# A change to a kernel

A Trainium2 kernel in raw Bass. Each change is traced through the code before it is run; then its result is given, and at the end why.

## The inputs

From the reference program:

~~~python
kernel_name = 'mk_lm_tower_d1_tok_ids1024_r4_229b86'
~~~

The reference program's inputs, by name, type and shape:

~~~text
x: int32 [64, 256]
L0_tok_freq_real_w: float32 [50257, 32]
L0_tok_freq_imag_w: float32 [50257, 32]
L0_tok_mode_weights: float32 [32]
L0_tok_phase_offset: float32 [32]
L0_tok_fte_w: float32 [64, 256]
L0_tok_fte_b: float32 [256]
L0_tok_pos_phases: float32 [1024, 256]
L0_tok_afno_wr: float32 [8, 32, 32, 32]
L0_tok_afno_wi: float32 [8, 32, 32, 32]
L0_tok_ln1_g: float32 [256]
L0_tok_ln1_b: float32 [256]
L0_tok_mlp_w1: float32 [256, 1024]
L0_tok_mlp_b1: float32 [1024]
L0_tok_mlp_w2: float32 [1024, 256]
L0_tok_mlp_b2: float32 [256]
L0_tok_ln2_g: float32 [256]
L0_tok_ln2_b: float32 [256]
L0_attn_Wq: float32 [256, 256]
L0_attn_bq: float32 [256]
L0_attn_Wk: float32 [256, 256]
L0_attn_bk: float32 [256]
L0_attn_Wv: float32 [256, 256]
L0_attn_bv: float32 [256]
L0_attn_q_conv: float32 [256, 4]
L0_attn_k_conv: float32 [256, 4]
L0_attn_v_conv: float32 [256, 4]
L0_attn_Wa: float32 [256, 16]
L0_attn_ba: float32 [16]
L0_attn_Wb: float32 [256, 16]
L0_attn_bb: float32 [16]
L0_attn_Wg: float32 [256, 256]
L0_attn_bg: float32 [256]
L0_attn_gn_scale: float32 [256]
L0_attn_gn_bias: float32 [256]
L0_attn_Wo: float32 [256, 256]
L0_attn_bo: float32 [256]
L0_ffn_ternary_weight: int32 [256, 256]
L0_ffn_bias: float32 [256]
L0_ffn_act_scale: float32 []
~~~

## The kernel

This version passes the check below. Parts that the changes do not touch are left out, as marked.

~~~python
import math
from contextlib import ExitStack
import concourse.bass as bass
import numpy as np
from concourse import mybir
FP32 = mybir.dt.float32
BF16 = mybir.dt.bfloat16
FP16 = mybir.dt.float16
INT32 = mybir.dt.int32
ALU = mybir.AluOpType
ACT = mybir.ActivationFunctionType
AX = mybir.AxisListType
P = 128
SLOTS = 2
# ... lines 15 to 19 left out
def done(n):
    return n + 1 + HEAD_START
def stored_to(n):
    return 16 * (n + 1)
class Steps:
    def __init__(self, eng, sem):
        self.eng, self.sem, self.base, self.n = eng, sem, 0, 0
# ... lines 27 to 32 left out
def turns(eng, stages, items, unroll=SLOTS):
    most = max(lag for _, lag in stages)
    def turn(k, start):
        for stage, lag in stages:
            if not isinstance(k, int) or 0 <= k - lag < items:
                stage(k - lag, (start - lag) % unroll)
    rounds = (items - most) // unroll
    for k in range(most):
        turn(k, k)
    if rounds > 0:
        with eng.Fori(0, rounds) as i:
            for w in range(unroll):
                turn(i * unroll + most + w, most + w)
    for k in range(most + max(rounds, 0) * unroll, items + most):
        turn(k, k)
class Scope:
# ... lines 49 to 55 left out
    def sb(self, name, shape, dt=FP32):
        return self.ctx.enter_context(self.nc.sbuf_tensor(f"{self.tag}_{name}", shape, dt))
    def ps(self, name, shape, dt=FP32):
        return self.ctx.enter_context(self.nc.psum_tensor(f"{self.tag}_{name}", shape, dt))
    def sem(self, name):
        self.held.append(self.nc.alloc_semaphore(f"{self.tag}_{name}"))
        return self.held[-1]
    def sems(self, name, n=SLOTS):
        return [self.sem(f"{name}{i}") for i in range(n)]
def embed_and_transform(nc, d, dims, modes_sb, afno_sb):
    B, T, D, M = dims["B"], dims["T"], dims["D"], dims["M"]
    TH, H2, F = T // P, D // P, 2 * M
    FLY = 4
    CHUNKS = H2 * (M // MODES_AT_ONCE) // (B // FLY)
    with ExitStack() as ctx:
        s = Scope(nc, ctx, "emb")
        ids = s.sb("ids", [P, B * TH], INT32)
        ident = s.sb("ident", [P, P])
# ... lines 74 to 84 left out
        rows = s.sb("rows", [P, FLY, TH, F])
# ... lines 86 to 92 left out
        loaded = s.sem("loaded")
        ones_set = s.sem("ones_set")
# ... lines 95 to 103 left out
        projected = s.sem("projected")
# ... lines 105 to 110 left out
        with nc.Block() as block:
            @block.sync
            def _(sp):
# ... lines 114 to 127 left out
                def store(b, slot):
                    sp.wait_ge(placed, done(b))
                    sp.dma_start(d["residual"][bass.ds(b, 1)].rearrange("a p c n -> p (a c) n"), x[:, slot])\
                        .then_inc(stored[slot], 16)
# ... lines 132 to 225 left out
            def _(pe):
# ... lines 227 to 239 left out
                def project(b, slot):
                    pe.wait_ge(rows_copied, done(b))
                    pe.wait_ge(products, done(b - 2))
                    for c in range(TH):
                        last = nc.tensor.matmul(p_x[slot % 2][:, c * D:(c + 1) * D], rows_t[:, slot, c * P:(c + 1) * P],
                                                weights[:], start=True, stop=True)
                    last.then_inc(projected, 1)
# ... lines 247 to 256 left out
def mix_modes(nc, dims, modes_sb, afno_sb, mixed_sb):
    B, D, M = dims["B"], dims["D"], dims["M"]
    H2, G = D // P, MODES_AT_ONCE
    NG = M // G
    with ExitStack() as ctx:
# ... lines 262 to 267 left out
        with nc.Block() as block:
            @block.tensor
            def _(pe):
                for h in range(H2):
                    for i in range(NG // SLOTS):
                        for slot in range(SLOTS):
                            n = h * NG + i * SLOTS + slot
                            pe.wait_ge(shrunk, done(n - SLOTS))
                            for g in range(G):
                                out = p_mix[slot][:, g * 2 * B:(g + 1) * 2 * B]
                                for part in range(2):
                                    first = (i * SLOTS + slot) * (G * 3) + g * 3 + 1 - part
                                    parts = modes_sb[:, h, first:first + 2, :].rearrange("p c b -> p (c b)")
# ... lines 281 to 300 left out
def layers(nc, d, dims, mixed_sb):
    B, T, D, M, H = dims["B"], dims["T"], dims["D"], dims["M"], dims["H"]
    NH, TB = dims["NH"], dims["TB"]
    H2, NP, HK = D // P, B // 2, H // P
    NT = 2 * T // P
    W = 2 * T
    KC = dims["KC"]
    NQ = 3 * H2
# ... lines 309 to 313 left out
    with ExitStack() as ctx:
        s = Scope(nc, ctx, "lay")
        ident = s.sb("ident", [P, P])
        ident16 = s.sb("ident16", [P, P], FP16)
        idft = s.sb("idft", [P, T])
        rows = s.sb("rows", [P, 5, D])
# ... lines 320 to 328 left out
        ones = s.sb("ones", [2, P])
# ... lines 330 to 340 left out
        hid = s.sb("hid", [P, HK, W])
# ... lines 342 to 349 left out
        gate = s.sb("gate", [P, H2, W])
        ab = s.sb("ab", [2 * NH, W])
        norms = [{k: s.sb(f"{k}{n}", sh) for k, sh in (("stats", [P, NT, 6]), ("mv", [P, NT, 2]), ("vare", [P, NT]),
                                                      ("nmean", [P, NT]), ("rstd", [P, NT]), ("shift", [P, NT]))}
                 for n in range(3)]
        b_conv = HK + 4 * H2
        b_norm = b_conv + 3 * H2 * KC
        p_t = [s.ps(f"p_t{i}", [P, 2, 512], FP16) for i in range(2)]
# ... lines 358 to 364 left out
        loaded, set_up = s.sem("loaded"), s.sem("set_up")
# ... lines 366 to 372 left out
        stats_done = [s.sem(f"stats_done{n}") for n in range(3)]
        mv_ready = [s.sem(f"mv_ready{n}") for n in range(3)]
        vare_ready = [s.sem(f"vare_ready{n}") for n in range(3)]
        rstd_ready = [s.sem(f"rstd_ready{n}") for n in range(3)]
        shift_ready = [s.sem(f"shift_ready{n}") for n in range(3)]
# ... lines 378 to 389 left out
        n_loads = 10
        with nc.Block() as block:
            @block.sync
            def _(sp):
# ... lines 394 to 418 left out
                def store_qkv(i, slot):
                    for n in range(NQ):
                        kind, hf = n // H2, n % H2
                        sp.wait_ge(silu_done, done(i * NQ + n))
                        for bb in range(2):
                            dst = d["qkv"][kind, :, bass.ds(i * 2 + bb, 1), hf * P:(hf + 1) * P, :]
# ... lines 425 to 434 left out
            def _(pool):
# ... lines 436 to 455 left out
                def row(n):
                    return rows[:, n:n + 1, :].broadcast_to([P, NT, D])
# ... lines 458 to 477 left out
            def _(dve):
# ... lines 479 to 522 left out
                def row(n):
                    return rows[:, n:n + 1, :].broadcast_to([P, NT, D])
# ... lines 525 to 560 left out
                def convolve(i, numbers):
                    for n in numbers:
                        u = i * NQ + n
                        kind, hf = n // H2, n % H2
# ... lines 565 to 567 left out
                        for k in range(KC):
                            tap = KC - 1 - k
                            w = cols[:, b_conv + n * KC + tap:b_conv + n * KC + tap + 1]
                            src = pre[:, n, :, tap:tap + T]
# ... lines 572 to 606 left out
            def _(act):
# ... lines 608 to 640 left out
                def project_rest(i, slot):
# ... lines 642 to 644 left out
                    nc.scalar.activation(ab[:], p_proj[NQ][0:2 * NH, :], ACT.Identity, bias=bab[:],
                                         scale=scale_cols[0:2 * NH, 3, 1:2]).then_inc(ab_ready, 1)
                def take_gates(i, slot):
                    act.wait_ge(gate_stored, stored_to(i))
                    for hf in range(H2):
                        n = NQ + 1 + hf
                        act.wait_ge(proj_done, done(i * USES + n))
                        nc.scalar.activation(gate[:, hf], p_proj[n][:, :], ACT.Silu,
                                             bias=cols[:, HK + NQ + hf:HK + NQ + hf + 1], scale=proj_scale).then_inc(gate_ready, 1)
# ... lines 654 to 675 left out
            def _(pe):
                for sm in (mix_turned, inverted, x2_turned, up_done, down_done, xn_turned, proj_done):
                    pe.sem_inc(sm, HEAD_START)
                pe.wait_ge(loaded, 16 * n_loads)
# ... lines 680 to 686 left out
                nc.tensor.transpose(p_y[0][0:2, 0:P], maxes[:], ident[:]).then_inc(max_turned, 1)
                pe.wait_ge(diag_ready, 1)
                nc.tensor.matmul(p_y[1][:, 0:2], ones[:], diag[:], start=True, stop=True).then_inc(max_spread, 1)
# ... lines 690 to 751 left out
                def project(i, uses):
                    pe.wait_ge(xnt_ready, done(i))
                    for n in uses:
                        if 4 <= n < USES - 1:
                            pe.wait_ge(pre_ready, done(i * NQ + n - 4))
                        elif n == USES - 1:
                            pe.wait_ge(ab_ready, done(i))
                        out = p_proj[n][:, :] if n != NQ else p_proj[n][0:2 * NH, :]
                        for c in range(H2):
                            if n == NQ:
                                at, width = 4 * H2 * D + c * 2 * NH, 2 * NH
                            else:
                                m = n if n < NQ else n - 1
                                at, width = (m // H2 * H2 + c) * D + (m % H2) * P, P
                            for m, (of_w, of_x) in enumerate(HALVES):
                                last = nc.tensor.matmul(out, wp[:, of_w, at:at + width], xnt[:, c, of_x],
                                                        start=(c + m == 0), stop=(c == H2 - 1 and m == 2))
                        last.then_inc(proj_done, 1)
# ... lines 770 to 773 left out
                turns(pe, [(turn_modes, 0), (inverse, 0), (mlp_up, 1), (mlp_down_first, 1), (turn_xn, 2),
                           (mlp_down_rest, 1), (turn_x2, 0), (drained, 0), (project_first, 2), (summed, 1), (project_rest, 2)], NP)
def delta_scan(nc, d, dims):
    B, T, NH, TB, D = dims["B"], dims["T"], dims["NH"], dims["TB"], dims["D"]
    DH = D // NH
    G, NTB = B * NH // P, T // TB
# ... lines 780 to 785 left out
    with ExitStack() as ctx:
        s = Scope(nc, ctx, "scan")
        ident = s.sb("ident", [P, P])
# ... lines 789 to 806 left out
        scales = s.sb("scales", [P, 2, G])
        S = [s.ps(f"S{x}", [P, GC, DH, DH]) for x in range(2)]
        Sk = s.ps("Sk", [P, GC, DH, DH])
        p_o = [s.ps(f"p_o{i}", [P, 512]) for i in range(SLOTS)]
        loaded, cleared = s.sem("loaded"), s.sem("cleared")
        ab_loaded, logits_clipped, ab_opened, ab_mixed, ab_ready = (s.sem("ab_loaded"), s.sem("logits_clipped"), s.sem("ab_opened"),
                                                                s.sem("ab_mixed"), s.sem("ab_ready"))
        first_loaded, group_loaded = s.sems("first_loaded", G), s.sem("group_loaded")
# ... lines 815 to 822 left out
        decayed = [s.sem(f"decayed{x}") for x in range(2)]
        state = [s.sem(f"state{x}") for x in range(2)]
        by_q_ready = [s.sem(f"by_q_ready{x}") for x in range(2)]
        o_summed, o_ready, o_totalled = s.sem("o_summed"), s.sem("o_ready"), s.sem("o_totalled")
# ... lines 827 to 832 stand in the diff
            .rearrange("p (g t) -> p g t", g=G)
        early = Sq[:, 0].rearrange("p e t g d -> p (e t g d)")[:, 0:4 * G * 2 * TB]\
            .rearrange("p (n g k t) -> p n g k t", n=4, g=G, k=2)
        over_alpha = Sq[:, 1].rearrange("p e t g d -> p (e t g d)")[:, 0:G * T].rearrange("p (g t) -> p g t", g=G)
        def groups(x):
            return slice(x * GC, (x + 1) * GC)
        def over_d(kind, slot, gs, t):
            return qk[:, slot, kind, gs, :, bass.ds(t, 1)].broadcast_to([P, gs.stop - gs.start, DH, DH])
        def last_step(tb, sg, st, slot):
            if isinstance(sg, int) and sg * SEG + st == 0:
                return tb * TB - 1, 1 - slot, TB - 1
            return tb * TB + sg * SEG + st - 1, slot, sg * SEG + st - 1
        def tiles(eng, segment):
            def tile(tb, slot, before, after):
                segment(tb, 0, slot, before, after)
# ... lines 848 to 850 left out
            with eng.Fori(0, (NTB - 2) // SLOTS) as k:
                for w in range(SLOTS):
                    tile(k * SLOTS + 1 + w, (1 + w) % SLOTS, True, True)
            tile(NTB - 1, 1, True, False)
        def steady(n):
            return small[:, n]
        with nc.Block() as block:
# ... lines 858 to 864 stand in the diff
                sp.dma_start(ident[:], d["ident"]).then_inc(loaded, 16)
                def load_first(g):
                    for kind in range(3):
                        src = d["qkv"][kind, 0, g * (B // G):(g + 1) * (B // G)].rearrange("b (h e) t -> (b h) (e t)", h=NH)
                        dst = qk[:, 0, kind, g] if kind < 2 else v[:, 0, g]
                        sp.dma_start(dst.rearrange("p e t -> p (e t)"), src).then_inc(first_loaded[g], 16)
                def load_group(tb, g, slot):
                    sp.wait_ge(squared, done(tb * G + g - 1))
                    for kind in range(3):
# ... lines 874 to 906 stand in the diff
                    pool.sem_inc(sm, HEAD_START)
                pool.sem_inc(normed, G)
                pool.sem_inc(factored, G)
                for x in range(2):
# ... lines 911 to 914 left out
                def fold(p, levels):
                    pool.wait_ge(squared, done(p))
                    for level in levels:
                        rows = DH >> (level + 1)
                        to = squares[:, :, 0:rows] if rows > 1 else steady(0).rearrange("p k (a t) -> p k a t", a=1)
# ... lines 920 to 924 left out
                        ins.then_inc(summed if rows == 1 else folded, 1)
                def add_eps(p, root, norm):
                    pool.wait_ge(rooted, done(p))
                    pool.sem_inc(p_gate, 1)
                    nc.gpsimd.tensor_scalar(norm, root, 1e-6, 1.0, ALU.add, ALU.mult).then_inc(normed, 1)
# ... lines 930 to 945 left out
                def difference(x, n, t, slot):
                    pool.wait_ge(red[x], n + 1)
                    nc.gpsimd.tensor_tensor(u[x][:], v[:, slot, groups(x), :, bass.ds(t, 1)].rearrange("p g d a -> p g (d a)"),
                                            r[x][:], ALU.subtract).then_inc(u_ready[x], 1)
# ... lines 950 to 981 left out
                nc.gpsimd.tensor_tensor(scales[:, 0], tot[:, 5], half[:], ALU.pow).then_inc(t_step, 1)
            @block.scalar
            def _(act):
                for sm in (o_totalled, squared, rooted, inv_kept):
                    act.sem_inc(sm, HEAD_START)
# ... lines 987 to 1000 left out
                def keep_inv(p, g, slot, inv):
                    act.wait_ge(inverted, done(p))
                    nc.scalar.activation(inv_q[:, slot, bass.ds(g, 1)].rearrange("p a t -> p (a t)"), inv[:, 0], ACT.Copy).then_inc(inv_kept, 1)
# ... lines 1004 to 1048 left out
                nc.scalar.activation(inv_q[:, 0], early[:, 3, :, 0], ACT.Copy).then_inc(inv_kept, G)
# ... lines 1050 to 1053 left out
            def _(dve):
# ... lines 1055 to 1067 left out
                def reduce(x, n):
                    dve.wait_ge(prod[x], n + 1)
                    nc.vector.tensor_reduce(r[x][:], Sk[:].rearrange("p g e d -> p g d e"), AX.X, ALU.add).then_inc(red[x], 1)
# ... lines 1071 to 1075 left out
                def take_out(pair, t, slot, pair_slot):
                    dve.wait_ge(o_summed, done(pair))
                    dve.sem_inc(v_gate, 1)
                    nc.vector.tensor_tensor(o[:, slot, :, :, bass.ds(t, 2)],
                                            p_o[pair_slot][:, 0:2 * G * DH].rearrange("p (t g d) -> p g d t", t=2, g=G),
                                            inv_q[:, slot, :, bass.ds(t, 2)].rearrange("p g (a t) -> p g a t", a=1)
                                            .broadcast_to([P, G, DH, 2]), ALU.mult).then_inc(o_ready, 1)
                def segment(tb, sg, slot, before, after):
# ... lines 1084 to 1086 left out
                    for st in range(SEG):
                        n, t = tb * TB + sg * SEG + st, sg * SEG + st
                        for x in range(2):
# ... lines 1090 to 1093 left out
                            if before or st > 0:
                                m, m_slot, m_t = last_step(tb, sg, st, slot)
                                if isinstance(tb, int) and tb == 0 and opening and st == 1 and x == 0:
                                    dve.wait_ge(inv_kept, done(G - 1))
                                by_q(x, m, m_t, m_slot, (st - 1) % SEG // 2, (st - 1) % 2, tb * PAIRS + sg * 2 + (st - 1) // 2)
                            if before and x == 0 and st % 2 == 1:
                                if opening:
                                    take_out(pair - 2 + st // 2, TB - 4 + st - 1, 1 - slot, st // 2)
# ... lines 1102 to 1108 stand in the diff
                            if after and st == 2 and x == 1:
                                invert(p, steady(2), steady(3))
                for sm in (summed, inverted, o_ready, k_scaled):
                    dve.sem_inc(sm, HEAD_START)
# ... lines 1113 to 1116 left out
                for g in range(G):
                    if g == G // 2:
                        dve.wait_ge(ab_opened, 3)
                        nc.vector.scalar_tensor_tensor(out=over_alpha, in0=k_scale[:], scalar=1.0, in1=v_scale[:],
                                                       op0=ALU.add, op1=ALU.mult).then_inc(ab_mixed, 1)
# ... lines 1122 to 1125 left out
                    nc.vector.tensor_reduce(early[:, 0, g], o[:, :, g].rearrange("p k e t -> p k t e"), AX.X, ALU.add).then_inc(summed, 1)
                dve.wait_ge(rooted, done(G - 1))
                nc.vector.tensor_scalar(early[:, 2], early[:, 1], 1e-6, None, ALU.add).then_inc(first_step, 1)
# ... lines 1129 to 1132 left out
                nc.vector.tensor_tensor(first_factor, early[:, 3, :, 1], k_scale[:, :, 0:TB], ALU.mult).then_inc(first_step, 1)
# ... lines 1134 to 1144 left out
                dve.wait_ge(o_totalled, done(NTB * G - 1))
# ... lines 1146 to 1149 left out
                nc.vector.tensor_tensor(tot[:, 3], tot[:, 3], tot[:, 4], ALU.subtract).then_inc(var_ready, 1)
                dve.wait_ge(var_ready, 1)
                nc.vector.tensor_scalar(tot[:, 5], tot[:, 3], EPS, None, ALU.add).then_inc(t_step, 1)
# ... lines 1153 to 1155 left out
                nc.vector.tensor_scalar(scales[:, 1], tot[:, 4], -1.0, None, ALU.mult).then_inc(scales_ready, 1)
            @block.tensor
            def _(pe):
# ... lines 1159 to 1167 left out
                def add(x, n):
# ... lines 1169 to 1185 left out
                def two_steps(j, slot, has_last, has_second_last):
# ... lines 1187 to 1195 left out
                    add(1, j * 2 + 1)
# ... lines 1197 to 1200 left out
                with pe.Fori(0, T // 2 // SLOTS - 1) as k:
                    for slot in range(SLOTS):
                        two_steps(k * SLOTS + SLOTS + slot, slot, True, True)
                sum_quarter(T // 2 - 2, 0, 3)
# ... lines 1205 to 1307 stand in the diff
                    steps.at(i * 3)
                    vare, nmean, rstd, rq, shift = (st[k][:, slot] for k in ("vare", "nmean", "rstd", "rq", "shift"))
                    nc.gpsimd.tensor_scalar(vare, st["mv"][:, slot, :, 1], EPS, 1.0, ALU.add, ALU.mult)
                    steps(nc.gpsimd.tensor_scalar(nmean, st["mv"][:, slot, :, 0], -1.0, 0.0, ALU.mult, ALU.add))
# ... lines 1312 to 1363 stand in the diff
                    dve.sem_inc(v_gate, 1)
# ... lines 1365 to 1371 stand in the diff
                    nc.vector.tensor_scalar(rounded[:], xs[:, slot], ROUND, ROUND, ALU.add, ALU.subtract).then_inc(q_step, 1)
                    dve.wait_ge(q_step, i * 2 + 1)
                    nc.vector.tensor_tensor(same[:], rounded[:], rounded[:], ALU.is_equal)
# ... lines 1375 to 1452 stand in the diff
    tok = {k[len("L0_tok_"):]: np.asarray(v) for k, v in inputs.items() if k.startswith("L0_tok_")}
    V, M = tok["freq_real_w"].shape
    D = tok["fte_w"].shape[1]
    NBLK, bs = D // tok["afno_wr"].shape[2], tok["afno_wr"].shape[2]
    H2 = D // P
# ... lines 1458 to 1468 left out
    G = MODES_AT_ONCE
# ... lines 1470 to 1484 left out
    H = tok["mlp_w1"].shape[1]
    NH, KC = attn["Wa"].shape[1], attn["q_conv"].shape[1]
# ... lines 1487 to 1502 left out
    spread = np.zeros((NH, D), np.float32)
    for n in range(NH):
        spread[n, n * (D // NH):(n + 1) * (D // NH)] = 1.0
    out |= {
# ... lines 1507 to 1509 left out
        "rows2": np.broadcast_to(np.stack([attn["bo"], ffn["bias"]]), (P, 2, D)).copy(),
        "ternary": np.ascontiguousarray(ffn["ternary_weight"].T),
        "act_scale": np.broadcast_to(ffn["act_scale"], (P, 1)).copy(),
    }
    return out, dict(B=B, T=T, D=D, M=M, V=V, H=H, NH=NH, KC=KC, TB=32)
def scratch_shapes(dims):
    B, T, D, NH, TB = (dims[k] for k in ("B", "T", "D", "NH", "TB"))
    return {
        "residual": (B, P, T // P, D),
        "hidden": (B // 2, P, 2 * T // P, D),
# ... lines 1520 to 1526 stand in the diff
    B, D, M = dims["B"], dims["D"], dims["M"]
    d = dict(d)
    for name, shape in scratch_shapes(dims).items():
        d[name] = nc.dram_tensor(f"scratch_{name}", shape, FP32).ap()
# ... lines 1531 to 1541 left out
def kernel(**inputs):
    import concourse.bacc as bacc
    from concourse.bass_utils import run_bass_kernel_spmd
    arrays, dims = layout(inputs)
# ... lines 1546 to 1552 left out
~~~

## The check

Each version is built for the chip and then run in the instruction-level simulator with its race detector on. The run must end, and the outputs must be finite and agree with the reference within bounds. A version can fail by a data race, a semaphore race, a deadlock, NaN or inf, wrong values, a read of memory that it has not written, or a refusal by the build. The simulator fills memory that was never written with NaN and refuses most reads of bytes that still belong to an earlier tile.

## Change 1, to the kernel above

~~~diff
--- before.py
+++ after.py
@@ -827,6 +827,7 @@
         o_stored = s.sems("o_stored")
         LOWEST = -60.0
         ALPHA_MIN = 1.0 / (1.0 + math.exp(-LOWEST))
+        s_gate = s.sem("s_gate")
         a_gate, v_gate, e_gate, p_gate = s.sem("a_gate"), s.sem("v_gate"), s.sem("e_gate"), s.sem("p_gate")
         var_ready, t_step, scales_ready, scales_stored = s.sem("var_ready"), s.sem("t_step"), s.sem("scales_ready"), s.sem("scales_stored")
         first_factor = Sq[:, 0].rearrange("p e t g d -> p (e t g d)")[:, 4 * G * 2 * TB:4 * G * 2 * TB + G * TB]\
@@ -858,7 +859,7 @@
             @block.sync
             def _(sp):
                 for slot in range(SLOTS):
-                    sp.sem_inc(o_stored[slot], 16)
+                    sp.sem_inc(o_stored[slot], 16 * G)
                 for kind, to in ((0, alpha), (1, v_scale)):
                     sp.dma_start(to[:], d["ab"][kind].rearrange("(g b) h t -> (b h) g t", g=G)).then_inc(ab_loaded, 16)
                 sp.dma_start(half[:], d["half"][:, 0:G]).then_inc(loaded, 16)
@@ -874,33 +875,37 @@
                         src = d["qkv"][kind, bass.ds(tb, 1), bass.ds(g * (B // G), B // G)].rearrange("a b (h e) t -> (b h) (a e t)", h=NH)
                         dst = qk[:, slot, kind, bass.ds(g, 1)] if kind < 2 else v[:, slot, bass.ds(g, 1)]
                         sp.dma_start(dst.rearrange("p a e t -> p (a e t)"), src).then_inc(group_loaded, 16)
-                def store(tb, slot):
+                def store(tb, g, slot):
                     sp.wait_ge(o_ready, done(tb * PAIRS + PAIRS - 1))
-                    dst = d["o"][bass.ds(tb, 1)].rearrange("a (g b) (h e) t -> (b h) (a g) (e t)", g=G, h=NH)
-                    sp.dma_start(dst, o[:, slot].rearrange("p g e t -> p g (e t)")).then_inc(o_stored[slot], 16)
+                    sp.sem_inc(s_gate, 1)
+                    dst = d["o"][bass.ds(g * (B // G), B // G), :, bass.ds(tb * TB, TB)].rearrange("b (h e) t -> (b h) e t", h=NH)
+                    sp.dma_start(dst, o[:, slot, bass.ds(g, 1)].rearrange("p a e t -> p (a e) t")).then_inc(o_stored[slot], 16)
                 def tile(tb, slot, before):
                     if before:
                         for x in range(2):
                             sp.wait_ge(by_q_ready[x], done(tb * TB - 1))
                     load_group(tb + 1, 0, 1 - slot)
                     if before:
-                        store(tb - 1, 1 - slot)
+                        store(tb - 1, 0, 1 - slot)
                     with sp.Fori(1, G) as g:
                         load_group(tb + 1, g, 1 - slot)
+                        if before:
+                            store(tb - 1, g, 1 - slot)
                 for g in range(G):
                     load_first(g)
                 tile(0, 0, False)
                 with sp.Fori(0, (NTB - 2) // SLOTS) as k:
                     for w in range(SLOTS):
                         tile(k * SLOTS + 1 + w, (1 + w) % SLOTS, True)
-                store(NTB - 2, 0)
-                store(NTB - 1, 1)
+                for tb, slot in ((NTB - 2, 0), (NTB - 1, 1)):
+                    for g in range(G):
+                        store(tb, g, slot)
                 sp.wait_ge(scales_ready, 1)
                 for part in range(2):
                     sp.dma_start(d["scales"][part].rearrange("(g b) h -> (b h) g", g=G), scales[:, part], allow_slow_non_contiguous=True).then_inc(scales_stored, 16)
                 sp.wait_ge(scales_stored, 32)
                 for slot in range(SLOTS):
-                    sp.wait_ge(o_stored[slot], stored_to(NTB // SLOTS))
+                    sp.wait_ge(o_stored[slot], G * stored_to(NTB // SLOTS))
             @block.gpsimd
             def _(pool):
                 for sm in (normed, factored, v_scaled):
@@ -1102,7 +1107,7 @@
                                 else:
                                     if st == 1:
                                         dve.wait_ge(inv_kept, done(tb * G + G - 1))
-                                        dve.wait_ge(o_stored[slot], (tb - slot) * (16 // SLOTS) + 16)
+                                        dve.wait_ge(o_stored[slot], (tb - slot) * (16 * G // SLOTS) + 16 * G)
                                         if not isinstance(tb, int) or tb > 1:
                                             dve.wait_ge(o_totalled, done((tb - 1) * G - 1))
                                     take_out(pair - 2 + st // 2, sg * SEG - 4 + st - 1, slot, st // 2)
@@ -1205,103 +1210,104 @@
                 for quarter in range(QUARTERS):
                     sum_quarter(T // 2 - 1, 1, quarter)
 def finish(nc, d, dims):
-    B, T, NH, TB, D = dims["B"], dims["T"], dims["NH"], dims["TB"], dims["D"]
+    B, T, NH, D = dims["B"], dims["T"], dims["NH"], dims["D"]
     H2, NP, NT, W = D // P, B // 2, 2 * T // P, 2 * T
     QMAX = 127.0
-    FLY = 4
+    FLY, LONG = 4, 16
     with ExitStack() as ctx:
         s = Scope(nc, ctx, "fin")
         ident = s.sb("ident", [P, P])
         identb = s.sb("identb", [P, P], BF16)
+        ones = s.sb("ones", [P, P], BF16)
         spread = s.sb("spread", [NH, H2, P])
         sc = s.sb("sc", [NH, 2, B])
         gn = s.sb("gn", [P, 2, H2])
         gsc = s.sb("gsc", [P, 2, H2, B])
         wo = s.sb("wo", [P, H2, D])
         rows = s.sb("rows", [P, 2, D])
+        row_left = s.sb("row_left", [P, 2, D])
+        row_part = s.sb("row_part", [P, 2, D], BF16)
+        row_parts = s.sb("row_parts", [P, 2, D], BF16)
         tern = s.sb("tern", [P, H2, D], INT32)
         ternf = s.sb("ternf", [P, H2, D])
         rest = s.sb("rest", [P, H2, D])
         parts = s.sb("parts", [P, 3, H2, D], BF16)
         qs = s.sb("qs", [P, 4])
         half = s.sb("half", [P, NT])
-        o = s.sb("o", [P, FLY, H2, 2, T])
+        o = s.sb("o", [P, FLY, H2, W])
         gate = s.sb("gate", [P, FLY, H2, W])
-        hid = s.sb("hid", [P, FLY, NT, D])
-        o_n = s.sb("o_n", [P, FLY, H2, W])
-        y = s.sb("y", [P, FLY, H2, W])
-        h2r = s.sb("h2r", [P, FLY, NT, D])
-        h2 = s.sb("h2", [P, FLY, NT, D])
+        hid = s.sb("hid", [P, LONG, NT, D])
         xs = s.sb("xs", [P, FLY, NT, D])
         rounded = s.sb("rounded", [P, NT, D], BF16)
         clipped = s.sb("clipped", [P, NT, D], BF16)
         same = s.sb("same", [P, NT, D], BF16)
         xq = s.sb("xq", [P, FLY, NT, D], BF16)
         xqt = s.sb("xqt", [P, FLY, H2, W], BF16)
-        outs = s.sb("outs", [P, FLY, NT, D])
         st = {k: s.sb(k, [P, FLY, *sh]) for k, sh in (("stats", [NT, 6]), ("mv", [NT, 2]), ("vare", [NT]), ("nmean", [NT]),
                                                       ("rstd", [NT]), ("rq", [NT]), ("shift", [NT]))}
-        p_g = s.ps("p_g", [P, 512])
         p_o = [s.ps(f"p_o{i}", [P, 512]) for i in range(4)]
         p_f = [s.ps(f"p_f{i}", [P, 512]) for i in range(2)]
         p_t = s.ps("p_t", [P, H2, 512], BF16)
+        p_g = p_f[0]
         loaded, v_step, parts_ready, gsc_ready, spread_done = (s.sem("loaded"), s.sem("v_step"), s.sem("parts_ready"),
                                                                s.sem("gsc_ready"), s.sem("spread_done"))
-        in_loaded = s.sems("in_loaded", FLY)
-        hid_biased, h2_biased = s.sem("hid_biased"), s.sem("h2_biased")
+        ones_set, sc_loaded = s.sem("ones_set"), s.sem("sc_loaded")
+        in_loaded, hid_loaded = s.sems("in_loaded", FLY), s.sems("hid_loaded", LONG)
         o_normed, gated, projected, h2_ready = s.sem("o_normed"), s.sem("gated"), s.sem("projected"), s.sem("h2_ready")
         stats_done, mv_ready, p_step, shift_ready = s.sem("stats_done"), s.sem("mv_ready"), s.sem("p_step"), s.sem("shift_ready")
         xs_ready, q_step, xq_ready = s.sem("xs_ready"), s.sem("q_step"), s.sem("xq_ready")
         turned, xqt_ready, multiplied, out_ready = s.sem("turned"), s.sem("xqt_ready"), s.sem("multiplied"), s.sem("out_ready")
-        out_stored = s.sems("out_stored", FLY)
+        out_stored = s.sems("out_stored", LONG)
         v_gate, p_gate, a_gate, t_gate = s.sem("v_gate"), s.sem("p_gate"), s.sem("a_gate"), s.sem("t_gate")
-        n_loads = 9
+        n_loads = 8
         with nc.Block() as block:
             @block.sync
             def _(sp):
-                for slot in range(FLY):
-                    sp.sem_inc(out_stored[slot], 16)
-                sp.dma_start(ident[:], d["ident"]).then_inc(loaded, 16)
-                sp.dma_start(spread[:], d["spread"]).then_inc(loaded, 16)
-                sp.dma_start(sc[:], d["scales"].rearrange("k b h -> h k b"), allow_slow_non_contiguous=True).then_inc(loaded, 16)
-                sp.dma_start(gn[:], d["gn"]).then_inc(loaded, 16)
-                sp.dma_start(wo[:], d["wo"].rearrange("(c p) n -> p c n", p=P)).then_inc(loaded, 16)
-                sp.dma_start(rows[:], d["rows2"]).then_inc(loaded, 16)
                 sp.dma_start(tern[:], d["ternary"].rearrange("(c p) n -> p c n", p=P)).then_inc(loaded, 16)
                 sp.dma_start(qs[:, 0:1], d["act_scale"]).then_inc(loaded, 16)
+                sp.dma_start(ident[:], d["ident"]).then_inc(loaded, 16)
+                sp.dma_start(rows[:], d["rows2"]).then_inc(loaded, 16)
+                sp.dma_start(spread[:], d["spread"]).then_inc(loaded, 16)
+                sp.dma_start(gn[:], d["gn"]).then_inc(loaded, 16)
                 sp.dma_start(half[:], d["half"][:, 0:NT]).then_inc(loaded, 16)
-                def load(i, slot):
-                    sp.wait_ge(gated, done(i - FLY))
-                    sp.wait_ge(h2_ready, done(i - FLY))
+                sp.dma_start(wo[:], d["wo"].rearrange("(c p) n -> p c n", p=P)).then_inc(loaded, 16)
+                sp.dma_start(sc[:], d["scales"].rearrange("k b h -> h k b"), allow_slow_non_contiguous=True).then_inc(sc_loaded, 16)
+                def load(i, long):
+                    slot = long % FLY
+                    sp.wait_ge(projected, done(i - FLY))
+                    sp.sem_inc(t_gate, 1)
                     for hf in range(H2):
-                        for bb in range(2):
-                            src = d["o"][:, bass.ds(i * 2 + bb, 1), hf * P:(hf + 1) * P, :].rearrange("k a p t -> p (k a) t")
-                            sp.dma_start(o[:, slot, hf, bb].rearrange("p (k t) -> p k t", t=TB), src).then_inc(in_loaded[slot], 16)
+                        src = d["o"][bass.ds(i * 2, 2), hf * P:(hf + 1) * P, :].rearrange("b p t -> p b t")
+                        sp.dma_start(o[:, slot, hf].rearrange("p (b t) -> p b t", t=T), src).then_inc(in_loaded[slot], 16)
                     sp.dma_start(gate[:, slot], d["gate"][bass.ds(i, 1)].rearrange("a p c t -> p (a c) t")).then_inc(in_loaded[slot], 16)
-                    sp.dma_start(hid[:, slot], d["hidden"][bass.ds(i, 1)].rearrange("a p c n -> p (a c) n")).then_inc(in_loaded[slot], 16)
-                def store(i, slot):
+                    if not isinstance(i, int) or i >= LONG:
+                        sp.wait_ge(out_stored[long], (i - long) * (16 // LONG))
+                    sp.dma_start(hid[:, long], d["hidden"][bass.ds(i, 1)].rearrange("a p c n -> p (a c) n")).then_inc(hid_loaded[long], 16)
+                def store(i, long):
                     sp.wait_ge(out_ready, done(i))
-                    sp.dma_start(d["out"][bass.ds(i * 2, 2)].rearrange("b (c p) n -> p (b c) n", p=P), outs[:, slot])\
-                        .then_inc(out_stored[slot], 16)
-                turns(sp, [(load, 0), (store, 7)], NP, FLY)
-                for slot in range(FLY):
-                    sp.wait_ge(out_stored[slot], stored_to(NP // FLY))
-            IN = 16 * (2 * H2 + 2)
+                    sp.dma_start(d["out"][bass.ds(i * 2, 2)].rearrange("b (c p) n -> p (b c) n", p=P), hid[:, long])\
+                        .then_inc(out_stored[long], 16)
+                turns(sp, [(load, 0), (store, 10)], NP, LONG)
+                for long in range(LONG):
+                    sp.wait_ge(out_stored[long], 16 * (NP // LONG))
+            IN = 16 * (H2 + 1)
             def inputs(eng, i, slot):
                 eng.wait_ge(in_loaded[slot], (i - slot) * (IN // FLY) + IN)
-            def row(n):
-                return rows[:, n:n + 1, :].broadcast_to([P, NT, D])
             @block.gpsimd
             def _(pool):
-                for sm in (hid_biased, h2_biased, shift_ready):
+                for sm in (gated, shift_ready):
                     pool.sem_inc(sm, HEAD_START)
+                nc.gpsimd.memset(ones[:], 1.0).then_inc(ones_set, 1)
                 pool.wait_ge(loaded, 16 * n_loads)
                 pool.wait_ge(parts_ready, 1)
                 steps = Steps(pool, p_step)
-                def bias_hidden(i, slot):
+                def gate_outputs(i, long):
+                    slot = long % FLY
                     inputs(pool, i, slot)
-                    nc.gpsimd.tensor_tensor(hid[:, slot], hid[:, slot], row(0), ALU.add).then_inc(hid_biased, 1)
-                def scales(i, slot):
+                    pool.wait_ge(o_normed, done(i))
+                    nc.gpsimd.tensor_tensor(o[:, slot], o[:, slot], gate[:, slot], ALU.mult).then_inc(gated, 1)
+                def scales(i, long):
+                    slot = long % FLY
                     pool.wait_ge(mv_ready, done(i))
                     pool.wait_ge(xs_ready, done(i - FLY))
                     pool.sem_inc(p_gate, 1)
@@ -1312,52 +1318,55 @@
                     steps(nc.gpsimd.tensor_tensor(rstd, vare, half[:], ALU.pow))
                     steps(nc.gpsimd.tensor_tensor(rq, rstd, qs[:, 2:3].broadcast_to([P, NT]), ALU.mult))
                     nc.gpsimd.tensor_tensor(shift, nmean, rq, ALU.mult).then_inc(shift_ready, 1)
-                def bias_h2(i, slot):
-                    pool.wait_ge(h2_ready, done(i))
-                    pool.wait_ge(out_ready, done(i - FLY))
-                    nc.gpsimd.tensor_tensor(h2[:, slot], h2r[:, slot], row(1), ALU.add).then_inc(h2_biased, 1)
-                turns(pool, [(scales, 2), (bias_h2, 2), (bias_hidden, 0)], NP, FLY)
+                turns(pool, [(gate_outputs, 1), (scales, 4)], NP, LONG)
             @block.vector
             def _(dve):
-                for sm in (gated, h2_ready, stats_done, mv_ready, xq_ready, out_ready):
+                for sm in (h2_ready, stats_done, mv_ready, xq_ready, out_ready):
                     dve.sem_inc(sm, HEAD_START)
                 step = Steps(dve, v_step)
                 dve.wait_ge(loaded, 16 * n_loads)
                 step(nc.vector.tensor_scalar(qs[:, 1:2], qs[:, 0:1], 1e-5, None, ALU.max))
                 step(nc.vector.reciprocal(qs[:, 2:3], qs[:, 1:2]))
                 step(nc.vector.tensor_copy(identb[:], ident[:]))
-                step(nc.vector.tensor_copy(ternf[:], tern[:]))
-                step(nc.vector.tensor_scalar(ternf[:], ternf[:], -1.0, None, ALU.add))
-                for k in range(3):
-                    step(nc.vector.tensor_copy(parts[:, k], ternf[:]))
-                    step(nc.vector.tensor_copy(rest[:], parts[:, k]))
-                    step(nc.vector.tensor_tensor(ternf[:], ternf[:], rest[:], ALU.subtract))
+                dve.wait_ge(sc_loaded, 16)
                 dve.wait_ge(spread_done, 1)
                 for hf in range(H2):
                     v = p_g[:, hf * 2 * B:(hf + 1) * 2 * B].rearrange("p (k b) -> p k b", k=2)
                     step(nc.vector.tensor_scalar(gsc[:, 0, hf], v[:, 0], gn[:, 0, hf:hf + 1], None, ALU.mult))
                     step(nc.vector.tensor_scalar(gsc[:, 1, hf], v[:, 1], gn[:, 0, hf:hf + 1], gn[:, 1, hf:hf + 1], ALU.mult, ALU.add))
+                dve.sem_inc(gsc_ready, 1)
+                step(nc.vector.tensor_scalar(rows[:, 1], rows[:, 1], qs[:, 2:3], None, ALU.mult))
+                for k in range(3):
+                    step(nc.vector.tensor_copy(row_part[:], rows[:]))
+                    if k < 2:
+                        step(nc.vector.tensor_copy(row_left[:], row_part[:]))
+                        step(nc.vector.tensor_tensor(rows[:], rows[:], row_left[:], ALU.subtract))
+                    if k == 0:
+                        step(nc.vector.tensor_scalar(row_parts[:], row_part[:], ident[:, 0:1], None, ALU.mult))
+                    else:
+                        step(nc.vector.scalar_tensor_tensor(out=row_parts[:], in0=row_part[:], scalar=ident[:, k:k + 1],
+                                                            in1=row_parts[:], op0=ALU.mult, op1=ALU.add))
+                step(nc.vector.tensor_copy(ternf[:], tern[:]))
+                step(nc.vector.tensor_scalar(ternf[:], ternf[:], -1.0, None, ALU.add))
+                for k in range(3):
+                    step(nc.vector.tensor_copy(parts[:, k], ternf[:]))
+                    if k < 2:
+                        step(nc.vector.tensor_copy(rest[:], parts[:, k]))
+                        step(nc.vector.tensor_tensor(ternf[:], ternf[:], rest[:], ALU.subtract))
                 dve.sem_inc(parts_ready, 1)
-                def gate_outputs(i, slot):
-                    inputs(dve, i, slot)
-                    dve.wait_ge(o_normed, done(i))
-                    dve.wait_ge(projected, done(i - FLY))
-                    nc.vector.tensor_tensor(y[:, slot], o_n[:, slot], gate[:, slot], ALU.mult).then_inc(gated, 1)
-                def residual(i, slot):
+                def residual(i, long):
+                    slot = long % FLY
                     dve.wait_ge(projected, done(i))
-                    dve.wait_ge(hid_biased, done(i))
-                    dve.wait_ge(h2_biased, done(i - FLY))
-                    dve.wait_ge(xs_ready, done(i - FLY))
+                    dve.wait_ge(hid_loaded[long], (i - long) * (16 // LONG) + 16)
                     for bb in range(2):
                         js = slice(bb * NT // 2, (bb + 1) * NT // 2)
-                        last = nc.vector.tensor_tensor(h2r[:, slot, js],
-                                                       p_o[slot % 2 * 2 + bb][:, :].rearrange("p (c n) -> p c n", n=D),
-                                                       hid[:, slot, js], ALU.add)
+                        last = nc.vector.tensor_tensor(hid[:, long, js], p_o[slot % 2 * 2 + bb][:, :].rearrange("p (c n) -> p c n", n=D),
+                                                       hid[:, long, js], ALU.add)
                     last.then_inc(h2_ready, 1)
                     dve.wait_ge(h2_ready, done(i))
                     dve.wait_ge(mv_ready, done(i - FLY))
                     for j in range(NT):
-                        last = nc.vector.bn_stats(st["stats"][:, slot, j], h2r[:, slot, j])
+                        last = nc.vector.bn_stats(st["stats"][:, slot, j], hid[:, long, j])
                     last.then_inc(stats_done, 1)
                     dve.wait_ge(stats_done, done(i))
                     dve.wait_ge(shift_ready, done(i - FLY))
@@ -1365,7 +1374,8 @@
                     for j in range(NT):
                         last = nc.vector.bn_aggr(st["mv"][:, slot, j], st["stats"][:, slot, j])
                     last.then_inc(mv_ready, 1)
-                def quantise(i, slot):
+                def quantise(i, long):
+                    slot = long % FLY
                     dve.wait_ge(xs_ready, done(i))
                     dve.wait_ge(turned, done(i - FLY))
                     dve.wait_ge(xq_ready, done(i - 1))
@@ -1375,78 +1385,92 @@
                     nc.vector.tensor_scalar(clipped[:], rounded[:], -QMAX, QMAX, ALU.max, ALU.min).then_inc(q_step, 1)
                     dve.wait_ge(q_step, i * 2 + 2)
                     nc.vector.tensor_tensor(xq[:, slot], clipped[:], same[:], ALU.mult).then_inc(xq_ready, 1)
-                def output(i, slot):
+                def output(i, long):
                     dve.wait_ge(multiplied, done(i))
-                    dve.wait_ge(h2_biased, done(i))
-                    dve.wait_ge(out_stored[slot], (i - slot) * (16 // FLY) + 16)
                     for bb in range(2):
                         js = slice(bb * NT // 2, (bb + 1) * NT // 2)
-                        last = nc.vector.scalar_tensor_tensor(out=outs[:, slot, js], in0=p_f[bb][:, :].rearrange("p (c n) -> p c n", n=D),
-                                                              scalar=qs[:, 1:2], in1=h2[:, slot, js], op0=ALU.mult, op1=ALU.add)
+                        last = nc.vector.scalar_tensor_tensor(out=hid[:, long, js], in0=p_f[bb][:, :].rearrange("p (c n) -> p c n", n=D),
+                                                              scalar=qs[:, 1:2], in1=hid[:, long, js], op0=ALU.mult, op1=ALU.add)
                     last.then_inc(out_ready, 1)
-                turns(dve, [(gate_outputs, 1), (residual, 2), (quantise, 3), (output, 6)], NP, FLY)
+                turns(dve, [(output, 9), (residual, 3), (quantise, 6)], NP, LONG)
             @block.scalar
             def _(act):
                 for sm in (o_normed, xs_ready, xqt_ready):
                     act.sem_inc(sm, HEAD_START)
-                act.wait_ge(parts_ready, 1)
-                def norm_outputs(i, slot):
+                act.wait_ge(gsc_ready, 1)
+                def norm_outputs(i, long):
+                    slot = long % FLY
                     inputs(act, i, slot)
-                    act.wait_ge(gated, done(i - FLY))
                     act.sem_inc(a_gate, 1)
                     for hf in range(H2):
                         for bb in range(2):
-                            last = nc.scalar.activation(o_n[:, slot, hf, bb * T:(bb + 1) * T], o[:, slot, hf, bb], ACT.Identity,
+                            ts = slice(bb * T, (bb + 1) * T)
+                            last = nc.scalar.activation(o[:, slot, hf, ts], o[:, slot, hf, ts], ACT.Identity,
                                                         bias=gsc[:, 1, hf, bass.ds(i * 2 + bb, 1)],
                                                         scale=gsc[:, 0, hf, bass.ds(i * 2 + bb, 1)])
                     last.then_inc(o_normed, 1)
-                def scale_x(i, slot):
+                def scale_x(i, long):
+                    slot = long % FLY
                     act.wait_ge(shift_ready, done(i))
                     act.wait_ge(xq_ready, done(i - FLY))
                     for j in range(NT):
-                        last = nc.scalar.activation(xs[:, slot, j], h2r[:, slot, j], ACT.Identity,
+                        last = nc.scalar.activation(xs[:, slot, j], hid[:, long, j], ACT.Identity,
                                                     bias=st["shift"][:, slot, j:j + 1], scale=st["rq"][:, slot, j:j + 1])
                     last.then_inc(xs_ready, 1)
-                def copy_turned(i, slot):
+                def copy_turned(i, long):
                     act.wait_ge(turned, done(i))
                     act.wait_ge(multiplied, done(i - FLY))
-                    nc.scalar.activation(xqt[:, slot], p_t[:, :, :], ACT.Copy).then_inc(xqt_ready, 1)
-                turns(act, [(scale_x, 3), (norm_outputs, 0), (copy_turned, 4)], NP, FLY)
+                    nc.scalar.activation(xqt[:, long % FLY], p_t[:, :, :], ACT.Copy).then_inc(xqt_ready, 1)
+                turns(act, [(norm_outputs, 0), (scale_x, 5), (copy_turned, 7)], NP, LONG)
             @block.tensor
             def _(pe):
                 for sm in (projected, turned, multiplied):
                     pe.sem_inc(sm, HEAD_START)
                 pe.wait_ge(loaded, 16 * n_loads)
+                pe.wait_ge(sc_loaded, 16)
                 for hf in range(H2):
                     last = nc.tensor.matmul(p_g[:, hf * 2 * B:(hf + 1) * 2 * B], spread[:, hf],
                                             sc[:].rearrange("h k b -> h (k b)"), start=True, stop=True)
                 last.then_inc(spread_done, 1)
+                pe.wait_ge(ones_set, 1)
                 pe.wait_ge(parts_ready, 1)
-                def project(i, slot):
+                def bias(to, n):
+                    nc.tensor.matmul(to[:, :], ones[:], row_parts[:, n:n + 1].broadcast_to([P, 2, D]), start=True, stop=False,
+                                     skip_group_check=True)
+                def project(i, long):
+                    slot = long % FLY
                     pe.wait_ge(gated, done(i))
                     pe.wait_ge(h2_ready, done(i - 2))
-                    for j in range(NT):
-                        for hf in range(H2):
-                            last = nc.tensor.matmul(p_o[slot % 2 * 2 + j // 2][:, (j % 2) * D:(j % 2 + 1) * D],
-                                                    y[:, slot, hf, j * P:(j + 1) * P], wo[:, hf], start=(hf == 0), stop=(hf == H2 - 1))
+                    for bb in range(2):
+                        to = p_o[slot % 2 * 2 + bb]
+                        bias(to, 0)
+                        for j in (bb * 2, bb * 2 + 1):
+                            for hf in range(H2):
+                                last = nc.tensor.matmul(to[:, (j % 2) * D:(j % 2 + 1) * D], o[:, slot, hf, j * P:(j + 1) * P], wo[:, hf],
+                                                        start=False, stop=(hf == H2 - 1), skip_group_check=True)
                     last.then_inc(projected, 1)
-                def turn_integers(i, slot):
+                def turn_integers(i, long):
+                    slot = long % FLY
                     pe.wait_ge(xq_ready, done(i))
                     pe.wait_ge(xqt_ready, done(i - 1))
                     for hf in range(H2):
                         for j in range(NT):
                             last = nc.tensor.transpose(p_t[:, hf, j * P:(j + 1) * P], xq[:, slot, j, hf * P:(hf + 1) * P], identb[:])
                     last.then_inc(turned, 1)
-                def multiply(i, slot):
+                def multiply(i, long):
+                    slot = long % FLY
                     pe.wait_ge(xqt_ready, done(i))
                     pe.wait_ge(out_ready, done(i - 1))
-                    for j in range(NT):
-                        for k in range(3):
-                            for hf in range(H2):
-                                last = nc.tensor.matmul(p_f[j // 2][:, (j % 2) * D:(j % 2 + 1) * D], xqt[:, slot, hf, j * P:(j + 1) * P],
-                                                        parts[:, k, hf], start=(k + hf == 0), stop=(k == 2 and hf == H2 - 1))
+                    for bb in range(2):
+                        bias(p_f[bb], 1)
+                        for j in (bb * 2, bb * 2 + 1):
+                            for k in range(3):
+                                for hf in range(H2):
+                                    last = nc.tensor.matmul(p_f[bb][:, (j % 2) * D:(j % 2 + 1) * D], xqt[:, slot, hf, j * P:(j + 1) * P],
+                                                            parts[:, k, hf], start=False, stop=(k == 2 and hf == H2 - 1),
+                                                            skip_group_check=True)
                     last.then_inc(multiplied, 1)
-                turns(pe, [(project, 1), (turn_integers, 4), (multiply, 5)], NP, FLY)
+                turns(pe, [(project, 2), (turn_integers, 7), (multiply, 8)], NP, LONG)
 def layout(inputs):
     x = np.asarray(inputs["x"])
     B, T = x.shape
@@ -1520,7 +1544,7 @@
         "qkv": (3, T // TB, B, D, TB),
         "gate": (B // 2, P, D // P, 2 * T),
         "ab": (2, B, NH, T),
-        "o": (T // TB, B, D, TB),
+        "o": (B, D, T),
         "scales": (2, B, NH),
     }
 def program(nc, d, dims):
~~~

### Trace

1. Hunks in order.
   - `delta_scan`: `s_gate` is added. `o_stored[slot]` now starts at `16 * G`, and `store` becomes per group. It writes `d["o"]` as `[b, d, t]` and runs inside `sp.Fori(1, G)`. The final wait and the DVE wait scale by G.
   - `finish` memory: `o_n`, `y`, `h2r`, `h2` and `outs` go. `hid` gets 16 slots. `ones`, `row_left`, `row_part` and `row_parts` are new. `p_g` becomes `p_f[0]`. `hid_loaded`, `ones_set` and `sc_loaded` are new, and `out_stored` has 16 entries.
   - `finish` engines: SP loads are reordered, with `n_loads = 8`. Pool takes gating and drops the bias adds. DVE splits the bias rows into bf16 parts and works in place on `hid`. ACT normalises `o` in place. PE starts each `p_o` and `p_f` bank with a bias matmul. All lags change and the unroll is 16.
   - Scratch `"o"` becomes `(B, D, T)`.

2. Scan store addressing. The destination `"b (h e) t -> (b h) e t"` merges b (stride D*T) with h (stride e*T, NH times e*T = D*T), so (b h) is one step. The source is `o[:, slot, ds(g,1)]` as `p (a e) t` with a = 1. Group g holds batches `g*(B//G)` onward, exactly as `load_group` fills `qk`. `finish` reads `d["o"][ds(i*2,2), hf*P.., :]` as `p b t`, consistent with `(B, D, T)`.

3. Scan store counts. The DVE waits for `(tb - slot) * (16 * G // SLOTS) + 16 * G`. For tb 0 or 1 that is 16G, the head start. For tb 2 it is 32G, meaning all G stores of tile 0. The last waits are `G * stored_to(NTB // SLOTS)` = 16G(NTB/2 + 1), the exact total. Could several DMAs on one semaphore make a partial count look complete? The wait asks for the full sum. Stores of tile tb need an `o_ready` that the DVE gives only after that wait, so no later DMA fills the count.

4. Can the interleaved stores deadlock? SP in tile tb issues `load_group(tb+1, g)` after `squared` of group g-1 of that tile, then `store(tb-1, g)`. The `o_ready` wait was already met by the g = 0 store, in the same place as before. The remaining condition is `squared` up to group G-2 of tile tb+1. It depends on loads SP has already issued, not on the DVE's later `o_stored` wait in tile tb+1. No ring forms in the printed lines.

5. Geometry of `finish`. `p_o` views `(c n)` with two D columns in 512, and `p_t[:, hf, j*P..]` has W = 512, so D = 256, T = 256, NT = 4, H2 = 2. The former separate `p_g` holds `H2*2*B` ≤ 512 columns. In SBUF five 16 KiB buffers leave and `hid` grows by 48 KiB, so the total falls. PSUM is 4 + 2 + 1 = 7 banks. The new semaphores bring `finish` to 62, under the 256 on the core, of which some are reserved.

6. Does the `p_g` alias collide? The spread matmuls write `p_f[0]`. The DVE reads it in the `gsc` steps after `spread_done`. The first `bias(p_f[0], 1)` waits for `parts_ready`, raised after those steps. PE and DVE are therefore never in that bank together.

7. Setup. SP issues tern, qs, ident, rows, spread, gn, half and wo: 8 loads. `sc` has `sc_loaded`, awaited by PE and DVE. `ones` is written by Pool and PE waits for `ones_set`. ACT waits only for `gsc_ready`; its other inputs come behind `in_loaded`, `shift_ready` and `turned`. The body of `Steps.__call__` is left out; the old `parts_ready` increment relied on it the same way.

8. Bias values. At k = 0, `row_parts = row_part * ident[:,0]` keeps partition 0. At k = 1 and 2 the residual parts land on partitions 1 and 2, every other product being zero. All partitions are written. `ones.T @ row_parts` sums three bf16 parts, nearly 24 bits of the row. Row 1 is multiplied by `qs[:,2]` = 1/`qs[:,1]`, and `output` multiplies by `qs[:,1]`, giving the original bias. `rows` loses its value only after each copy, and row 0 is unscaled for `p_o`.

9. Accumulation. `bias` uses `start=True` over all 512 columns and 128 partitions. The Trainium skill (PSUM) states that this clears the bank's bits, overwrites, and sets them; later matmuls with `start=False` then add. The old per-column starts are gone, so no group clears another. The moving operand is `[P, 2, D]` with a zero step, 512 columns of bf16 against bf16 `ones`; the output is `[P, 512]`. Does the differing rank stop the build? Element counts agree and the output is at most one bank. The Trainium skill does not say how the builder compares ranks, so a small risk stays.

10. `turns` with unroll 16. The slot is `(start - lag) % 16`, equal to the item modulo 16 in prologue, loop and tail. With NP = 32, SP has `most` = 10 and one round covering k = 10..25; the tail is 26..41. Item 10's wait, if it is made at all, is `out_stored[10] >= 0`, trivial. Item 16 waits `out_stored[0] >= 16`, store 0 having been issued at k = 10. Item 31 waits `out_stored[15] >= 16`, issued at k = 25. The last wait is `16 * (NP // LONG)` with no head start, exact when 16 divides NP. B is set in lines that do not print a number; a store is still issued for every item.

11. Input counts. `IN` = 48. For i = 5, slot 1, the wait is 4*12 + 48 = 96, two loads of three DMAs. `hid_loaded[long]` wants `(i - long) + 16`: 16 for i = 3, 32 for i = 19. The next load into an `in_loaded` slot waits for `projected(i-4)`, which follows `gated` and so the full earlier count. A reload of `hid[long]` follows the store, so counts never mix.

12. In-place `o`: DMA, ACT (after `in_loaded`), Pool (after `o_normed`), PE (after `gated`), then DMA again after `projected(i-4)`. `gate[slot]` is read by Pool before `gated`. ACT and Pool are both ordered by semaphores, and Pool never reads its own previous output across cores.

13. In-place `hid`: the DVE writes it in `residual`, reads it in `bn_stats` after `h2_ready`, and ACT reads it in `scale_x`. Does `output` overwrite while ACT still reads? It waits `multiplied(i)`, behind `xqt_ready(i)`, `turned(i)`, `xq_ready(i)` and `xs_ready(i)`; the latter sits on the last ACT read, and the skill's PSUM page gives ACT's queue as strict FIFO. The SP store follows `out_ready`.

14. Small buffers. `stats` is guarded by `mv_ready(i-4)`, `mv` by `shift_ready(i-4)`, and the Pool columns by `xs_ready(i-4)`. `xs` has `xq_ready(i-4)`, `xq` has `turned(i-4)`, and `xqt` has `multiplied(i-4)`. `p_o` is guarded by `h2_ready(i-2)`, `p_f` by `out_ready(i-1)`, and `p_t` by `xqt_ready(i-1)`. Each head start is raised by its producer, with `gated` moved to Pool.

15. Deadlock in turn k. SP `load(k)` needs PE turn k-2. Pool needs ACT k-1 and DVE k-1. DVE needs PE k-1 and ACT k-1. PE `project(k-2)` needs Pool k-1 and DVE k-1; `multiply(k-8)` needs `out_ready(k-9)` from DVE turn k's first stage, which needs only PE k-1. ACT `copy_turned(k-7)` needs PE turn k, whose `turn_integers` needs ACT k-1. `norm_outputs(k)` needs SP turn k. All edges point back or to an acyclic same-turn stage.

16. No fault has been found. The riskiest new access is the in-place `output` write to `hid[:, long]`, closed by `dve.wait_ge(multiplied, done(i))` and, for the reload, by `sp.wait_ge(out_stored[long], ...)`. The residual risk is builder acceptance of the broadcast bias operand, or rounding moved by the new summation order. The forecast is a pass.

Verdict before the run: it passes the check (chance of passing: 83 in 100).

### Result

The version passed the check. It also gave the right result on a Trainium2 chip.

## Why change 1 passed

A near version failed with a semaphore race:

~~~text
SemaphoreRace: SP (I-9671) increments semaphore 111:fin_hid_loaded0 from 16 to 32 and is not ordered after DVE (I-10455)'s wait for it >= 16, which can be met by SP (I-9647) (incremented it to 16) and also by this update: on hardware the wait may pass after either.
~~~

From that version to this one:

~~~diff
--- before.py
+++ after.py
@@ -1253,10 +1253,10 @@
                                                                s.sem("gsc_ready"), s.sem("spread_done"))
         ones_set, sc_loaded = s.sem("ones_set"), s.sem("sc_loaded")
-        in_loaded, hid_loaded = s.sems("in_loaded", FLY), s.sems("hid_loaded", FLY)
+        in_loaded, hid_loaded = s.sems("in_loaded", FLY), s.sems("hid_loaded", LONG)
         o_normed, gated, projected, h2_ready = s.sem("o_normed"), s.sem("gated"), s.sem("projected"), s.sem("h2_ready")
         stats_done, mv_ready, p_step, shift_ready = s.sem("stats_done"), s.sem("mv_ready"), s.sem("p_step"), s.sem("shift_ready")
         xs_ready, q_step, xq_ready = s.sem("xs_ready"), s.sem("q_step"), s.sem("xq_ready")
         turned, xqt_ready, multiplied, out_ready = s.sem("turned"), s.sem("xqt_ready"), s.sem("multiplied"), s.sem("out_ready")
-        out_stored = s.sems("out_stored", FLY)
+        out_stored = s.sems("out_stored", LONG)
         v_gate, p_gate, a_gate, t_gate = s.sem("v_gate"), s.sem("p_gate"), s.sem("a_gate"), s.sem("t_gate")
         n_loads = 8
@@ -1282,13 +1282,13 @@
                     sp.dma_start(gate[:, slot], d["gate"][bass.ds(i, 1)].rearrange("a p c t -> p (a c) t")).then_inc(in_loaded[slot], 16)
                     if not isinstance(i, int) or i >= LONG:
-                        sp.wait_ge(out_stored[slot], (i - slot) * (16 // FLY) - 16 * (LONG // FLY - 1))
-                    sp.dma_start(hid[:, long], d["hidden"][bass.ds(i, 1)].rearrange("a p c n -> p (a c) n")).then_inc(hid_loaded[slot], 16)
+                        sp.wait_ge(out_stored[long], (i - long) * (16 // LONG))
+                    sp.dma_start(hid[:, long], d["hidden"][bass.ds(i, 1)].rearrange("a p c n -> p (a c) n")).then_inc(hid_loaded[long], 16)
                 def store(i, long):
                     sp.wait_ge(out_ready, done(i))
                     sp.dma_start(d["out"][bass.ds(i * 2, 2)].rearrange("b (c p) n -> p (b c) n", p=P), hid[:, long])\
-                        .then_inc(out_stored[long % FLY], 16)
+                        .then_inc(out_stored[long], 16)
                 turns(sp, [(load, 0), (store, 10)], NP, LONG)
-                for slot in range(FLY):
-                    sp.wait_ge(out_stored[slot], 16 * (NP // FLY))
+                for long in range(LONG):
+                    sp.wait_ge(out_stored[long], 16 * (NP // LONG))
             IN = 16 * (H2 + 1)
             def inputs(eng, i, slot):
@@ -1358,5 +1358,5 @@
                     slot = long % FLY
                     dve.wait_ge(projected, done(i))
-                    dve.wait_ge(hid_loaded[slot], (i - slot) * (16 // FLY) + 16)
+                    dve.wait_ge(hid_loaded[long], (i - long) * (16 // LONG) + 16)
                     for bb in range(2):
                         js = slice(bb * NT // 2, (bb + 1) * NT // 2)
~~~

The easiest place to break was the count of the `hid` loads. For items below 16, `load(i)` waits only for `projected(i-4)` before its inputs, while `residual` reads `hid` after its own wait. PE raises `projected(0)` without needing `hid`, so nothing in it shows that DVE has passed its wait for item 0.

The near version kept `hid_loaded[slot]` with 4 semaphores. Item 4 then raised `fin_hid_loaded0` from 16 to 32 while DVE's wait for at least 16, meant for item 0, could still be open. The message names this SP increment and DVE wait. The Trainium skill (DMA page) tells why it matters: two DMAs in flight on one semaphore can fill a count before the earlier one has landed.

Here both lines use `hid_loaded[long]`. The next increment of that semaphore is item i+16, behind `sp.wait_ge(out_stored[long], (i - long) * (16 // LONG))`. For item 16 that is 16, met only by store 0. Store 0 waits for `out_ready(0)`, which DVE raises in `output(0)`, after `residual(0)` passed its wait. The rule, from the message and that page, is that an increment of a shared count must be ordered after the earlier wait it could satisfy, or after the increments that wait counted. `out_stored` also went from 4 to 16 semaphores.

The trace in hindsight. The forecast was right. Step 11 decided it: "A reload of `hid[long]` follows the store, so counts never mix", with step 10's 16 for item 16. It did not spell out the chain through `out_ready` to DVE's own wait. Step 1 is false in "All lags change": `load` stays at 0, `norm_outputs` at 0 and `gate_outputs` at 1. The pass settles step 9's doubt about the `[P, 2, D]` bias operand and the rounding doubt in step 16. Step 4 rested partly on left-out scan lines, and steps 6 to 8 on the unseen `Steps` body.

To carry over. When a buffer ring is made deeper than the ring that paces its loads, give its load semaphores the same depth, and check that each later increment of one is ordered after the consumer's earlier wait on it, or after the increments that wait counted.
